# A change to a kernel

A Trainium2 kernel in Tile for eight cores. Each change is traced through the code before it is run; then its result is given, and at the end why.

## The inputs

From the reference program:

~~~python
kernel_name = 'mk_sandwich_d1_jaxref_r8_02f88b'
~~~

The reference program's inputs, by name, type and shape, before any split over the cores:

~~~text
L0_attn_x: bfloat16 [8, 512, 128]
L0_attn_W_in: bfloat16 [128, 128]
L0_attn_W_router: bfloat16 [4, 128]
L0_attn_W_kv: bfloat16 [256, 128]
L0_attn_W_beta: bfloat16 [128, 128]
L0_attn_b_beta: bfloat16 [4, 32]
L0_attn_W_q: bfloat16 [32, 128]
L0_attn_W_out: bfloat16 [128, 32]
L0_ffn_w1_w: bfloat16 [512, 128]
L0_ffn_w1_s: bfloat16 [512]
L0_ffn_w2_w: bfloat16 [512, 128]
L0_ffn_w2_s: bfloat16 [512]
L0_ffn_h1_w: bfloat16 [512, 512]
L0_ffn_h1_s: bfloat16 [512]
L0_ffn_h2_w: bfloat16 [512, 512]
L0_ffn_h2_s: bfloat16 [512]
L0_ffn_w3_w: bfloat16 [128, 512]
L0_ffn_w3_s: bfloat16 [128]
~~~

## The kernel

This version passes the check below.

~~~python
import numpy as np
import concourse.bass as bass
from concourse import mybir
from contextlib import ExitStack
dt = mybir.dt
A = mybir.AluOpType
F = mybir.ActivationFunctionType
AX = mybir.AxisListType.X
T = 512
NB = 4
NS = 32
WS = [112, 112, 112, 112, 64]
WO = [0, 112, 224, 336, 448]
NW = len(WS)
WM = max(WS)
G = 4
PC = 28
f32, f16, bf16 = dt.float32, dt.float16, dt.bfloat16
def input_shard_spec():
    return {"L0_attn_x": (("core_a", "core_b", "hbm"), None, None)}
def _const(nc, pool, name, arr):
    arr = np.ascontiguousarray(arr, dtype=np.float32)
    src = nc.inline_tensor(arr)
    t = pool.tile(list(arr.shape), f32, name=name)
    nc.gpsimd.dma_start(t[:], src[:])
    return t
def kernel(tc, ins, outs):
    nc = tc.nc
    x_in = ins["L0_attn_x"]
    g = lambda k: ins[k][:]
    V, S, PE, GP, SP = nc.vector, nc.scalar, nc.tensor, nc.gpsimd, nc.sync
    with ExitStack() as es:
        cst = es.enter_context(tc.sbuf_pool(name="cst", bufs=1))
        big = es.enter_context(tc.sbuf_pool(name="big", bufs=1))
        dram = es.enter_context(tc.tile_pool(name="dram", bufs=1, space=bass.MemoryType.DRAM))
        sps = es.enter_context(tc.psum_pool(name="sps", bufs=1))
        mps = es.enter_context(tc.psum_pool(name="mps", bufs=3))
        hps = es.enter_context(tc.psum_pool(name="hps", bufs=1))
        qps = es.enter_context(tc.psum_pool(name="qps", bufs=1))
        rps = [sps.tile([128, 512], f32, name=f"ps{k}")[:, 0:NS] for k in range(2)]
        def bank(dtype=f32):
            return mps.tile([128, 2048 // (4 if dtype == f32 else 2)], dtype, name="bank")
        p128 = np.arange(128)
        cc0 = 128
        misc = np.zeros((128, 128 + 112 + 116 + 1 + 16), np.float32)
        misc[:, 0:128] = np.eye(128)
        misc[:112, 128:240] = np.arange(112)[:, None] <= np.arange(112)[None, :]
        misc[:, 240:356] = np.arange(116)[None, :] + 1
        misc[:, 356] = p128
        misc[:, 357:373] = (np.arange(4)[None, :] < np.arange(4)[:, None]).reshape(1, 16)
        miscf = _const(nc, cst, "miscf", misc)
        ident = miscf[:, 0:128]
        iotap = miscf[:, 356:357]
        trimask = miscf[:, 357:373]
        m16 = cst.tile([128, 356], f16, name="m16")
        V.tensor_copy(m16[:], miscf[:, 0:356])
        ident16 = m16[:, 0:128]
        tri16 = m16[:, 128:240]
        iota1 = m16[:, 240:356]
        identb = cst.tile([128, 128], bf16, name="identb")
        V.tensor_copy(identb[:], ident)
        Mt = [big.tile([128, WM // 2, 2, 128], f16, name=f"M{h}") for h in range(2)]
        hist = big.tile([128, WM + 1, NS], f16, name="hist")
        histT = big.tile([128, 128, NS], f16, name="histT")
        Slast = big.tile([128, NS], f16, name="Slast")
        xres = big.tile([WM, NW, 128], bf16, name="xres")
        woT = big.tile([128, 128], f32, name="woT")
        w1s = big.tile([128, 1, 512], f16, name="w1s")
        w2s = big.tile([128, 1, 512], f16, name="w2s")
        h1s = big.tile([128, 4, 512], f16, name="h1s")
        h2s = big.tile([128, 4, 512], f16, name="h2s")
        w3s = big.tile([128, 4, 128], f16, name="w3s")
        wkvT = big.tile([128, NB, 64], bf16, name="wkvT")
        wbT = big.tile([128, 128], bf16, name="wbT")
        bb = big.tile([128, 128], bf16, name="bb")
        qtok = big.tile([WM, NW, NS], f32, name="qtok")
        smh = big.tile([WM, NW, NB], f32, name="smh")
        act = big.tile([WM, NW, NB], f16, name="act")
        uw16 = big.tile([WM, NW, NB], f16, name="uw16")
        xtok = big.tile([WM, NW, 128], f16, name="xtok")
        mine = big.tile([WM, NW, 128], bf16, name="mine")
        halfm = big.tile([128, 4], f32, name="halfm")
        neghalf = big.tile([128, 4], f32, name="neghalf")
        V.memset(halfm[:], 0.5)
        V.memset(neghalf[:], -0.5)
        scrA = [dram.tile([NB, W, 2, NS], f16, name=f"scrA{w}") for w, W in enumerate(WS)]
        scrB = [dram.tile([NB, W, 2, NS], f16, name=f"scrB{w}") for w, W in enumerate(WS)]
        hd = [dram.tile([128, 128, NS], f16, name=f"hd{k}") for k in range(2)]
        def rsqrt(pool, var, P, n, nm, eps=1e-5):
            v = pool.tile([128, n], f32, name=nm + "v")
            r = pool.tile([128, n], f32, name=nm + "r")
            V.tensor_scalar(v[0:P], var, eps, None, op0=A.add)
            GP.tensor_tensor(r[0:P], v[0:P], neghalf[0:P, 0:n], op=A.pow)
            return r
        with tc.sbuf_pool(name="pro", bufs=1) as pro:
            xs = pro.tile([128, 4, 128], bf16, name="xs")
            SP.dma_start(out=xs[:], in_=x_in[0].rearrange("(c p) d -> p c d", p=128))
            wnat = pro.tile([128, 5, 128], bf16, name="wnat")
            S.dma_start(out=wnat[:, 0], in_=g("L0_attn_W_in")[:, :])
            S.dma_start(out=wnat[:, 1:3], in_=g("L0_attn_W_kv").rearrange("(a p) d -> p a d", p=128))
            S.dma_start(out=wnat[:, 3], in_=g("L0_attn_W_beta")[:, :])
            SP.dma_start(out=wnat[0:32, 4], in_=g("L0_attn_W_q")[:, :])
            SP.dma_start(out=wnat[32:36, 4], in_=g("L0_attn_W_router")[:, :])
            wout = pro.tile([128, 32], bf16, name="wout")
            SP.dma_start(out=wout[:], in_=g("L0_attn_W_out")[:, :])
            S.dma_start(out=bb[:], in_=g("L0_attn_b_beta").rearrange("n i -> (n i)").partition_broadcast(128))
            st = pro.tile([128, 4, 6], f32, name="st")
            mv = pro.tile([128, 4, 2], f32, name="mv")
            for c in range(4):
                V.bn_stats(st[:, c], xs[:, c])
                V.bn_aggr(mv[:, c], st[:, c])
            rstd = rsqrt(pro, mv[:, :, 1], 128, 4, "rx")
            xh = pro.tile([128, 4, 128], f32, name="xh")
            pxt = bank()
            for c in range(4):
                V.tensor_scalar(xh[:, c], xs[:, c], mv[:, c, 0:1], rstd[:, c : c + 1], op0=A.subtract, op1=A.mult)
                PE.transpose(pxt[:, c * 128 : (c + 1) * 128], xh[:, c], ident)
            xhT = pro.tile([128, 512], f32, name="xhT")
            S.copy(xhT[:], pxt[:])
            winT = pro.tile([128, 128], f32, name="winT")
            wrq = pro.tile([128, 36], f32, name="wrq")
            pwt = bank(bf16)
            for a in range(4):
                PE.transpose(pwt[:, a * 128 : (a + 1) * 128], wnat[:, a], identb[:])
            PE.transpose(pwt[:, 512:548], wnat[0:36, 4], identb[0:36, 0:36])
            V.tensor_copy(winT[:], pwt[:, 0:128])
            V.tensor_scalar(wrq[:], pwt[:, 512:548], 0.5, None, op0=A.mult)
            V.tensor_scalar(
                wkvT[:].rearrange("p n k -> p (n k)"), pwt[:, 128:384], 0.5, None, op0=A.mult
            )
            V.tensor_scalar(wbT[:], pwt[:, 384:512], 0.5, None, op0=A.mult)
            wo4 = pro.tile([128, 4, 32], bf16, name="wo4")
            V.tensor_copy(wo4[:], wout[:].unsqueeze(1).to_broadcast([128, 4, 32]))
            pwo = bank(bf16)
            PE.transpose(pwo[:, 0:128], wo4[:].rearrange("p a b -> p (a b)"), identb[:])
            V.tensor_copy(woT[:], pwo[:, 0:128])
            pxp = bank()
            PE.matmul(pxp[:], winT[:], xhT[:], start=True, stop=True)
            th0 = pro.tile([128, 512], f32, name="th0")
            S.activation(th0[:], pxp[:], F.Tanh, scale=0.5)
            xp = pro.tile([128, 560], f32, name="xp")
            V.memset(xp[:, 512:560], 0.0)
            V.scalar_tensor_tensor(xp[:, 0:512], th0[:], 1.0, pxp[:], op0=A.add, op1=A.mult)
            plq = bank()
            for w in range(NW):
                PE.matmul(
                    plq[0:WM, w * 36 : w * 36 + 36], xp[:, WO[w] : WO[w] + WM], wrq[:], start=True, stop=True
                )
            lq = plq[0:WM, 0 : NW * 36].rearrange("p (w c) -> p w c", c=36)
            lg = pro.tile([WM, NW, 4], f32, name="lg")
            V.tensor_copy(lg[:], lq[:, :, 32:36])
            S.copy(qtok[:], lq[:, :, 0:32])
            for w in range(NW):
                pxk = bank()
                PE.transpose(pxk[0:WM, 0:128], xp[:, WO[w] : WO[w] + WM], ident)
                S.copy(xtok[:, w], pxk[0:WM, 0:128])
            B4 = [WM, NW, 4]
            mx = pro.tile([WM, NW], f32, name="mx")
            V.tensor_reduce(mx[:], lg[:], axis=AX, op=A.max)
            sm = pro.tile(B4, f32, name="sm")
            V.tensor_tensor(sm[:], lg[:], mx[:].unsqueeze(2).to_broadcast(B4), op=A.subtract)
            S.activation(sm[:], sm[:], F.Exp)
            sms = pro.tile([WM, NW], f32, name="sms")
            V.tensor_reduce(sms[:], sm[:], axis=AX, op=A.add)
            V.reciprocal(sms[:], sms[:])
            V.tensor_tensor(sm[:], sm[:], sms[:].unsqueeze(2).to_broadcast(B4), op=A.mult)
            V.tensor_scalar(smh[:], sm[:], 0.5, None, op0=A.mult)
            lgm = lg[:].unsqueeze(2).to_broadcast([WM, NW, 4, 4])
            lgn = lg[:].unsqueeze(3).to_broadcast([WM, NW, 4, 4])
            cmp = pro.tile([WM, NW, 4, 4], f32, name="cmp")
            eq = pro.tile([WM, NW, 4, 4], f32, name="eq")
            V.tensor_tensor(cmp[:], lgm, lgn, op=A.is_gt)
            V.tensor_tensor(eq[:], lgm, lgn, op=A.is_equal)
            eqf = eq[:].rearrange("p c n m -> p c (n m)")
            V.tensor_tensor(eqf, eqf, trimask[0:WM].unsqueeze(1).to_broadcast([WM, NW, 16]), op=A.mult)
            V.tensor_tensor(cmp[:], cmp[:], eq[:], op=A.add)
            rk = pro.tile(B4, f32, name="rk")
            V.tensor_reduce(rk[:], cmp[:], axis=AX, op=A.add)
            V.tensor_scalar(act[:], rk[:], 1.5, None, op0=A.is_lt)
            uw = pro.tile(B4, f32, name="uw")
            V.tensor_tensor(uw[:], sm[:], act[:], op=A.mult)
            V.tensor_reduce(sms[:], uw[:], axis=AX, op=A.add)
            V.tensor_scalar(sms[:], sms[:], 1e-8, None, op0=A.add)
            V.reciprocal(sms[:], sms[:])
            V.tensor_tensor(uw16[:], uw[:], sms[:].unsqueeze(2).to_broadcast(B4), op=A.mult)
        wk = es.enter_context(tc.sbuf_pool(name="wk", bufs=2))
        wk1 = es.enter_context(tc.sbuf_pool(name="wk1", bufs=1))
        rot = {
            nm: [wk1.tile([128, NS], f16, name=f"{nm}{k}") for k in range(4)] for nm in ("U", "dZ", "th", "ct")
        }
        pst = es.enter_context(tc.sbuf_pool(name="pst", bufs=1))
        V.memset(Slast[:], 0.0)
        for h in range(2):
            GP.memset(Mt[h][:], 0.0)
        win = {}
        def prep(w):
            W = WS[w]
            d = {}
            win[w] = d
            yield
            pc = bank()
            PE.matmul(pc[0:W, 0:4], tri16[0:W, 0:W], act[0:W, w], start=True, stop=True)
            pcb = bank()
            for n in range(4):
                PE.matmul(
                    pcb[:, n * W : (n + 1) * W],
                    act[0:W, w, n : n + 1].to_broadcast([W, 128]),
                    tri16[0:W, 0:W],
                    start=True,
                    stop=True,
                )
            yield
            posA = wk.tile([WM, 4], f32, name="posA")
            V.tensor_tensor(posA[0:W], pc[0:W, 0:4], act[0:W, w], op=A.mult)
            pcv = pcb[:, 0 : 4 * W].rearrange("p (n t) -> p n t", n=4)
            cm = wk.tile([1, 1], f32, name="cm")
            ci = wk.tile([1, 1], dt.int32, name="ci")
            V.tensor_reduce(cm[:], pcv[0:1, :, W - 1], axis=AX, op=A.max)
            yield
            d["ci"] = ci
            oh = wk.tile([128, 4, WM], f16, name="oh", bufs=3)
            d["oh"] = oh
            Gm = wk.tile([WM, 4, 116], f16, name="Gm")
            V.tensor_copy(ci[:], cm[:])
            V.tensor_scalar(Gm[0:W, 0, :], iota1[0:W], posA[0:W, 0:1], None, op0=A.is_equal)
            yield
            for n in range(1, 4):
                V.tensor_scalar(Gm[0:W, n, :], iota1[0:W], posA[0:W, n : n + 1], None, op0=A.is_equal)
                yield
            px = bank()
            for n in range(4):
                PE.matmul(px[:, n * 116 : n * 116 + 116], xtok[0:W, w], Gm[0:W, n], start=True, stop=True)
            V.tensor_scalar(oh[:, 0, 0:W], pcv[:, 0], iotap, None, op0=A.is_equal)
            yield
            xc = wk.tile([128, 4, 116], f16, name="xc")
            S.copy(xc[:].rearrange("p n t -> p (n t)")[:, 0:232], px[:, 0:232])
            V.tensor_scalar(oh[:, 1, 0:W], pcv[:, 1], iotap, None, op0=A.is_equal)
            pw = bank()
            for n in range(4):
                PE.matmul(pw[0:W, n : n + 1], Gm[0:W, n, 0:W], uw16[0:W, w, n : n + 1], start=True, stop=True)
            yield
            S.copy(xc[:].rearrange("p n t -> p (n t)")[:, 232:464], px[:, 232:464])
            V.tensor_scalar(oh[:, 2, 0:W], pcv[:, 2], iotap, None, op0=A.is_equal)
            yield
            V.tensor_scalar(oh[:, 3, 0:W], pcv[:, 3], iotap, None, op0=A.is_equal)
            pk = bank()
            for n in range(4):
                PE.matmul(pk[0:W, n * 64 : n * 64 + 64], xc[:, n, 0:W], wkvT[:, n], start=True, stop=True)
            yield
            kv = pk[0:W, 0:256].rearrange("p (n k j) -> p n k j", n=4, k=2)
            ksq = wk.tile([WM, 4, 32], f32, name="ksq")
            S.activation(ksq[0:W], kv[:, :, 0], F.Square)
            wc = wk.tile([WM, 4], f32, name="wc")
            V.tensor_copy(wc[0:W], pw[0:W, 0:4])
            pb = bank()
            for z in range(2):
                for n in range(4):
                    PE.matmul(
                        pb[0:W, z * 128 + n * 32 : z * 128 + n * 32 + 32],
                        xc[:, n, z : z + W],
                        wbT[:, n * 32 : n * 32 + 32],
                        start=True,
                        stop=True,
                    )
            yield
            wb = wk.tile([WM, 4, 32], f32, name="wb")
            GP.tensor_copy(wb[0:W], wc[0:W].unsqueeze(2).to_broadcast([W, 4, 32]))
            ss = wk.tile([WM, 4], f32, name="ss")
            V.tensor_reduce(ss[0:W], ksq[0:W], axis=AX, op=A.add)
            nrm = wk.tile([WM, 4], f32, name="nrm")
            GP.tensor_tensor(nrm[0:W], ss[0:W], halfm[0:W], op=A.pow)
            tA = wk.tile([WM, 4, 2, 32], f16, name="tA")
            tB = wk.tile([WM, 4, 2, 32], f16, name="tB")
            S.mul(tB[0:W, :, 0], kv[:, :, 1], -1.0)
            yield
            zb = wk.tile([WM, 2, 128], f32, name="zb")
            for z in range(2):
                V.tensor_tensor(zb[0:W, z], pb[0:W, z * 128 : z * 128 + 128], bb[0:W], op=A.add)
                yield
            S.activation(zb[0:W], zb[0:W], F.Tanh, scale=0.5)
            V.tensor_scalar(nrm[0:W], nrm[0:W], 1e-6, None, op0=A.add)
            yield
            b4 = lambda z: zb[0:W, z].rearrange("p (n i) -> p n i", n=4)
            GP.tensor_scalar(tA[0:W, :, 1], b4(0), 0.5, 0.5, op0=A.mult, op1=A.add)
            GP.tensor_scalar(b4(1), b4(1), 0.5, 0.5, op0=A.mult, op1=A.add)
            GP.tensor_tensor(tA[0:W, :, 0], b4(1), wb[0:W], op=A.mult)
            SP.dma_start(
                out=scrA[w][:].rearrange("n p q i -> p n (q i)"), in_=tA[0:W].rearrange("p n q i -> p n (q i)")
            )
            V.reciprocal(nrm[0:W], nrm[0:W])
            yield
            kn = wk.tile([WM, 4, 32], f16, name="kn")
            V.tensor_tensor(kn[0:W], kv[:, :, 0], nrm[0:W].unsqueeze(2).to_broadcast([W, 4, 32]), op=A.mult)
            yield
            S.copy(tB[0:W, :, 1], kn[0:W])
            SP.dma_start(
                out=scrB[w][:].rearrange("n p q i -> p n (q i)"), in_=tB[0:W].rearrange("p n q i -> p n (q i)")
            )
            ptk = bank(f16)
            PE.transpose(ptk[:, 0:W], kn[0:W].rearrange("p n i -> p (n i)"), ident16[0:W, 0:W])
            ptw = bank()
            PE.transpose(ptw[:, 0:W], wb[0:W].rearrange("p n i -> p (n i)"), ident[0:W, 0:W])
            yield
            kncol = wk.tile([128, WM], f16, name="kncol")
            wkcol = wk.tile([128, WM], f16, name="wkcol")
            okcol = wk.tile([128, WM], f16, name="okcol")
            wcol = wk.tile([128, WM], f32, name="wcol")
            omw = wk.tile([128, WM], f32, name="omw")
            S.mul(kncol[:, 0:W], ptk[:, 0:W], -1.0)
            yield
            S.copy(wcol[:, 0:W], ptw[:, 0:W])
            yield
            GP.memset(wkcol[:, 0:1], 0.0)
            GP.tensor_tensor(wkcol[:, 1:W], kncol[:, 1:W], wcol[:, 0 : W - 1], op=A.mult)
            GP.tensor_tensor(okcol[:, 0:W], kncol[:, 0:W], wkcol[:, 0:W], op=A.subtract)
            GP.tensor_scalar(omw[:, 0:W], wcol[:, 0:W], -1.0, 1.0, op0=A.mult, op1=A.add)
            d.update(kncol=kncol, wkcol=wkcol, okcol=okcol, wcol=wcol, omw=omw)
            d["bcb"] = wk.tile([128, WM, 2, NS], f16, name="bcb")
            d["KV"] = wk.tile([128, WM, NS], f16, name="KV")
            d["mc"] = {}
            yield
        def fetch(w, a, b):
            d = win[w]
            L = b - a
            stg = wk.tile([128, PC, 2, NS], f16, name="stg")
            d["stg", a] = stg
            for dst, src in ((stg[:, 0:L], scrB[w]), (d["bcb"][:, a:b], scrA[w])):
                for n in range(4):
                    SP.dma_start(
                        out=dst[32 * n : 32 * n + 32].rearrange("p t q i -> p (t q i)"),
                        in_=src[n, a:b].rearrange("t q i -> (t q i)").partition_broadcast(32),
                    )
        def build(w, a, b):
            d = win[w]
            L = b - a
            stg = d["stg", a]
            mc = wk.tile([128, PC, 2, NS], f16, name="mc")
            d["mc"][a] = mc
            cb = lambda c: c[:, a:b].unsqueeze(2).to_broadcast([128, L, NS])
            GP.tensor_tensor(mc[:, 0:L, 0], stg[:, 0:L, 1], cb(d["okcol"]), op=A.mult)
            GP.tensor_tensor(mc[:, 0:L, 1], stg[:, 0:L, 1], cb(d["wkcol"]), op=A.mult)
            GP.tensor_tensor(d["KV"][:, a:b], stg[:, 0:L, 0], cb(d["kncol"]), op=A.mult)
        def spread(w, a, b):
            H = WS[w] // 2
            h = 0 if a < H else 1
            mc = win[w]["mc"][a]
            for n in range(4):
                sl = slice(32 * n, 32 * n + 32)
                SP.dma_start(out=Mt[h][sl, a - h * H : b - h * H, :, sl], in_=mc[sl, 0 : b - a])
        def pieces(w, half):
            W = WS[w]
            lo, hi = (0, W // 2) if half == 0 else (W // 2, W)
            return [(a, min(a + PC, hi)) for a in range(lo, hi, PC)]
        sv = {}
        def step(w, s, last):
            d = win[w]
            W = WS[w]
            H = W // 2
            M = Mt[0][:, s] if s < H else Mt[1][:, s - H]
            bcb = d["bcb"]
            prev = sv["S1"]
            pt = rps[s % 2]
            U, dZ, th, ct = (rot[nm][s % 4][:] for nm in ("U", "dZ", "th", "ct"))
            PE.matmul(pt, ident16, d["KV"][:, s], start=True, stop=False)
            if s == 0:
                dZ0 = rot["dZ"][3][:]
                V.tensor_tensor(dZ0, prev, bcb[:, 0, 1], op=A.mult)
                PE.matmul(pt, M[:, 0], prev, start=False, stop=False)
                PE.matmul(pt, ident16, dZ0, start=False, stop=True)
            else:
                PE.matmul(pt, M[:, 0], sv["S2"], start=False, stop=False)
                PE.matmul(pt, ident16, sv["dZ"], start=False, stop=False)
                PE.matmul(pt, M[:, 1], sv["th"], start=False, stop=False)
                PE.matmul(pt, ident16, sv["ct"], start=False, stop=True)
            if s < W - 1:
                V.scalar_tensor_tensor(
                    dZ, prev, d["omw"][:, s : s + 1], bcb[:, s + 1, 1], op0=A.mult, op1=A.mult
                )
            S.activation(th, pt, F.Tanh)
            S.activation(U, prev, F.Copy, scale=d["omw"][:, s : s + 1])
            if s < W - 1:
                V.tensor_tensor(ct, th, bcb[:, s, 0], op=A.mult)
            if s == 0:
                GP.tensor_copy(hist[:, 0], prev)
            dst = Slast[:] if last else hist[:, s + 1]
            V.scalar_tensor_tensor(dst, th, d["wcol"][:, s : s + 1], U, op0=A.mult, op1=A.add)
            if last:
                GP.tensor_copy(hist[:, s + 1], Slast[:])
            sv.update(S2=prev, S1=dst, th=th, dZ=dZ, ct=ct)
        def flush(w, a, b):
            SP.dma_start(out=hd[w % 2][a:b].rearrange("q p i -> p q i"), in_=hist[:, a:b])
        def layernorm(src, dst, P, nm):
            st_ = wk.tile([128, 6], f32, name="lnst")
            mv_ = wk.tile([128, 2], f32, name="lnmv")
            V.bn_stats(st_[0:P], src)
            yield
            V.bn_aggr(mv_[0:P], st_[0:P])
            yield
            r_ = rsqrt(wk, mv_[0:P, 1:2], P, 1, "ln")
            yield
            yield
            V.tensor_scalar(dst, src, mv_[0:P, 0:1], r_[0:P], op0=A.subtract, op1=A.mult)
        def hload(w):
            SP.dma_start(out=histT[0 : WS[w] + 1], in_=hd[w % 2][0 : WS[w] + 1])
        def post(w):
            W = WS[w]
            oh = win[w]["oh"]
            prod = pst.tile([WM, NS, NB, NS], f16, name="prod")
            hf = histT[0 : W + 1].rearrange("p (n j) i -> p n j i", n=4)
            sq = qps.tile([128, 128], f32, name="sq")
            def gather(j0):
                ph = hps.tile([128, 4, NB, NS], f32, name="ph", bufs=2)
                for n in range(4):
                    PE.matmul(
                        ph[0:W, :, n], oh[0 : W + 1, n, 0:W], hf[:, n, j0 : j0 + 4], start=True, stop=True
                    )
                return ph
            ph = gather(0)
            yield
            for j0 in range(0, 32, 4):
                nx = gather(j0 + 4) if j0 < 28 else None
                for j in range(j0, j0 + 4, 2):
                    V.tensor_scalar(
                        prod[0:W, j], ph[0:W, j - j0], qtok[0:W, w, j : j + 1], None, op0=A.mult
                    )
                    S.activation(
                        prod[0:W, j + 1], ph[0:W, j + 1 - j0], F.Copy, scale=qtok[0:W, w, j + 1 : j + 2]
                    )
                    yield
                    for q in (j, j + 1):
                        PE.matmul(
                            sq[0:W],
                            ident16[0:W, 0:W],
                            prod[0:W, q].rearrange("p n i -> p (n i)"),
                            start=(q == 0),
                            stop=(q == 31),
                        )
                ph = nx
            yield
            sg = wk.tile([WM, 128], f32, name="sg")
            s2 = wk.tile([WM, 128], f32, name="s2")
            S.activation(sg[0:W], sq[0:W], F.Tanh, scale=0.5)
            S.activation(s2[0:W], sq[0:W], F.Square)
            yield
            s2v = s2[0:W].rearrange("p (n i) -> p n i", n=4)
            GP.tensor_tensor(s2v, s2v, smh[0:W, w].unsqueeze(2).to_broadcast([W, 4, 32]), op=A.mult)
            yield
            V.scalar_tensor_tensor(sg[0:W], sg[0:W], 1.0, s2[0:W], op0=A.add, op1=A.mult)
            yield
            po = bank()
            PE.transpose(po[:, 0:W], sg[0:W], ident[0:W, 0:W])
            yield
            oT = wk.tile([128, WM], f32, name="oT")
            S.copy(oT[:, 0:W], po[:, 0:W])
            yield
            py = bank()
            PE.matmul(py[0:W, 0:128], oT[:, 0:W], woT[:], start=True, stop=True)
            yield
            x1 = wk.tile([WM, 128], f32, name="x1")
            yield from layernorm(py[0:W, 0:128], x1[0:W], W, "a")
            yield
            V.tensor_tensor(x1[0:W], x1[0:W], xres[0:W, w], op=A.add)
            yield
            xh2 = wk.tile([WM, 128], f16, name="xh2")
            yield from layernorm(x1[0:W], xh2[0:W], W, "b")
            yield
            pz = bank(f16)
            PE.transpose(pz[:, 0:W], xh2[0:W], ident16[0:W, 0:W])
            yield
            z = wk.tile([128, WM], f16, name="z")
            S.copy(z[:, 0:W], pz[:, 0:W])
            yield
            p1, p2 = bank(), bank()
            for wt, pp in ((w1s, p1), (w2s, p2)):
                for m in range(4):
                    PE.matmul(
                        pp[:, m * W : (m + 1) * W], wt[:, 0, m * 128 : (m + 1) * 128], z[:, 0:W], start=True, stop=True
                    )
                yield
            sl_ = wk.tile([128, 4 * WM], f32, name="sl_")
            ha = wk.tile([128, 4 * WM], f16, name="ha")
            for m in range(0, 4, 2):
                r = slice(m * W, (m + 2) * W)
                S.activation(sl_[:, r], p1[:, r], F.Tanh, scale=0.5)
                yield
            for m in range(0, 4, 2):
                r = slice(m * W, (m + 2) * W)
                V.scalar_tensor_tensor(sl_[:, r], sl_[:, r], 1.0, p1[:, r], op0=A.add, op1=A.mult)
                yield
            for m in range(0, 4, 2):
                r = slice(m * W, (m + 2) * W)
                V.tensor_tensor(ha[:, r], sl_[:, r], p2[:, r], op=A.mult)
                yield
            for wt in (h1s, h2s):
                hb = wk.tile([128, 4 * WM], f16, name="hb")
                pp = bank()
                for m in range(4):
                    for kk in range(4):
                        PE.matmul(
                            pp[:, m * W : (m + 1) * W],
                            wt[:, kk, m * 128 : (m + 1) * 128],
                            ha[:, kk * W : (kk + 1) * W],
                            start=(kk == 0),
                            stop=(kk == 3),
                        )
                    yield
                    if m % 2:
                        r = slice((m - 1) * W, (m + 1) * W)
                        S.activation(hb[:, r], pp[:, r], F.Gelu)
                yield
                ha = hb
            pf = bank()
            for kk in range(4):
                PE.matmul(
                    pf[0:W, 0:128], ha[:, kk * W : (kk + 1) * W], w3s[:, kk], start=(kk == 0), stop=(kk == 3)
                )
            yield
            o1 = wk.tile([WM, 128], f32, name="o1")
            yield from layernorm(pf[0:W, 0:128], o1[0:W], W, "c")
            yield
            GP.tensor_tensor(mine[0:W, w], o1[0:W], x1[0:W], op=A.add)
        def ffn_weights():
            with tc.sbuf_pool(name="fw", bufs=1) as fw:
                for nm, kk, k in (("w1", 1, 512), ("w2", 1, 512), ("h1", 4, 512), ("h2", 4, 512), ("w3", 4, 128)):
                    t_ = fw.tile([128, 4, 512], bf16, name="raw", bufs=2)[:, 0:kk, 0:k]
                    SP.dma_start_transpose(out=t_, in_=g(f"L0_ffn_{nm}_w")[:, :])
                    s_ = fw.tile([128, 512], bf16, name="s_", bufs=2)[:, 0:k]
                    SP.dma_start(out=s_, in_=g(f"L0_ffn_{nm}_s").partition_broadcast(128))
                    o_ = dict(w1=w1s, w2=w2s, h1=h1s, h2=h2s, w3=w3s)[nm]
                    if o_ is w2s:
                        GP.tensor_scalar(s_, s_, 0.5, None, op0=A.mult)
                    for q in range(kk):
                        GP.tensor_tensor(o_[:, q], t_[:, q], s_, op=A.mult)
        for w in range(NW):
            SP.dma_start(out=xres[0 : WS[w], w], in_=x_in[0, WO[w] : WO[w] + WS[w]])
        V.memset(mine[:].rearrange("p w d -> p (w d)"), 0.0)
        V.memset(histT[:].rearrange("p q i -> p (q i)"), 0.0)
        def list_steps(gen, n, chunks):
            total = chunks
            done = 0
            k = 0
            for k in range(1, n + 1):
                while done < total * k / n:
                    if next(gen, "end") == "end":
                        break
                    done += 1
                yield
            for _ in gen:
                pass
        def run(*gens):
            for g_ in gens:
                for _ in g_:
                    pass
        def fill(w):
            for p in pieces(w, 1):
                fetch(w, *p)
            if w > 0:
                hload(w - 1)
            yield
            if w + 1 < NW:
                yield from prep(w + 1)
            for p in pieces(w, 1):
                build(w, *p)
                spread(w, *p)
                yield
            if w + 1 < NW:
                for p in pieces(w + 1, 0):
                    fetch(w + 1, *p)
                    build(w + 1, *p)
                    yield
            if w > 0:
                for _ in range(6 if w + 1 == NW else 0):
                    yield
                yield from post(w - 1)
        run(prep(0))
        for p in ((0, 8), (8, 28), (28, 56)):
            fetch(0, *p)
            build(0, *p)
            spread(0, *p)
        for k in range(2):
            SP.dma_start(out=hd[k][:], in_=histT[:])
        ET = mybir.EngineType
        ms = es.enter_context(ExitStack())
        ffn_weights()
        ms.enter_context(tc.manual_schedule(engines={ET.PE, ET.Activation, ET.DVE, ET.SP, ET.Pool}))
        sv.update(S1=Slast[:])
        for w in range(NW):
            W = WS[w]
            H = W // 2
            fl = list_steps(fill(w), H - 2, 34 if w == 0 else 110 if w + 1 < NW else 80)
            for s in range(H):
                if s == H - 1:
                    run(fl)
                step(w, s, s == H - 1)
                if s % 8 == 7:
                    flush(w, s - 7, s + 1)
                next(fl, None)
                if s == H - 6:
                    cnt = nc.values_load(win[w]["ci"][0:1, 0:1], min_val=0, max_val=W)
            if w + 1 < NW:
                for p in pieces(w + 1, 0):
                    spread(w + 1, *p)
            lo = H - H % 8
            flush(w, lo, H + 1)
            with ExitStack() as nest:
                for s0 in range(H, W, G):
                    nest.enter_context(tc.If(cnt > s0))
                    for s in range(s0, s0 + G):
                        step(w, s, s == s0 + G - 1)
                    flush(w, s0 + 1, s0 + G + 1)
            sv.update(S1=Slast[:], S2=None)
        ms.close()
        hload(NW - 1)
        run(post(NW - 1))
        every = pst.tile([WM, 8, NW, 128], bf16, name="every")
        with tc.collective(replica_groups=[list(range(8))], shared_outs=[every[:]], sems=1) as cc:
            (recv,) = cc.sems
            cc.remote_dma_broadcast_einops(
                every[:].rearrange("p r w d -> p r (w d)"),
                mine[:].rearrange("p w d -> p (w d)"),
                remote_sem=recv,
                repeat="R p f -> S p R f",
            )
            cc.wait_inc(recv, 16, acquire=[every[:]])
        for w in range(NW):
            (SP if w % 2 else S).dma_start(
                out=outs[0][:, WO[w] : WO[w] + WS[w]].rearrange("b p d -> p b d"), in_=every[0 : WS[w], :, w]
            )
~~~

## The check

Each version is built for the chip and then run in the instruction-level simulator with its race detector on. The run must end, and the outputs must be finite and agree with the reference within bounds. A version can fail by a data race, a semaphore race, a deadlock, NaN or inf, wrong values, a read of memory that it has not written, or a refusal by the build. The simulator fills memory that was never written with NaN and refuses most reads of bytes that still belong to an earlier tile. Tile gives a tile its slot at its first write; tiles of one tag take their slots in the order in which the code first writes them, while other ready work may be reordered; a deadlock over slots is found when the kernel is built. The race detector takes semaphore waits and drains, with what follows from them, as order. Queue order serves between TensorE's matmuls and transposes, except in the row-tile case below; on another engine it does not order a compute instruction's write after an earlier compute instruction's read, whatever the distance. It also counts as data races, when nothing orders them, two engines on one PSUM bank and 32-partition quadrant, reads included; two matmuls from different row tiles of one tiling mode into one bank and quadrant; and two Pool instructions in which different Q7 cores both read or both write the same 16 partitions, the cores being counted from each operand's start partition. A wait on an engine's compute instruction covers its earlier compute instructions. Most reads of SBUF or PSUM bytes last written under another tensor's name are refused, padding included.

## Change 1, to the kernel above

~~~diff
--- before.py
+++ after.py
@@ -9,12 +9,12 @@
 T = 512
 NB = 4
 NS = 32
-WS = [112, 112, 112, 112, 64]
-WO = [0, 112, 224, 336, 448]
+WS = [104, 104, 104, 104, 96]
+WO = [0, 104, 208, 312, 416]
 NW = len(WS)
 WM = max(WS)
 G = 4
-PC = 28
+PC = 26
 f32, f16, bf16 = dt.float32, dt.float16, dt.bfloat16
 def input_shard_spec():
     return {"L0_attn_x": (("core_a", "core_b", "hbm"), None, None)}
@@ -34,12 +34,13 @@
         big = es.enter_context(tc.sbuf_pool(name="big", bufs=1))
         dram = es.enter_context(tc.tile_pool(name="dram", bufs=1, space=bass.MemoryType.DRAM))
         sps = es.enter_context(tc.psum_pool(name="sps", bufs=1))
-        mps = es.enter_context(tc.psum_pool(name="mps", bufs=3))
+        mps = es.enter_context(tc.psum_pool(name="mps", bufs=2))
         hps = es.enter_context(tc.psum_pool(name="hps", bufs=1))
-        qps = es.enter_context(tc.psum_pool(name="qps", bufs=1))
         rps = [sps.tile([128, 512], f32, name=f"ps{k}")[:, 0:NS] for k in range(2)]
-        def bank(dtype=f32):
-            return mps.tile([128, 2048 // (4 if dtype == f32 else 2)], dtype, name="bank")
+        def bank(dtype=f32, name="bank"):
+            return mps.tile([128, 2048 // (4 if dtype == f32 else 2)], dtype, name=name)
+        def pbank(dtype=f32):
+            return bank(dtype, "pbank")
         p128 = np.arange(128)
         cc0 = 128
         misc = np.zeros((128, 128 + 112 + 116 + 1 + 16), np.float32)
@@ -198,9 +199,9 @@
             d = {}
             win[w] = d
             yield
-            pc = bank()
+            pcb = pbank()
+            pc = pcb[:, 448:452]
             PE.matmul(pc[0:W, 0:4], tri16[0:W, 0:W], act[0:W, w], start=True, stop=True)
-            pcb = bank()
             for n in range(4):
                 PE.matmul(
                     pcb[:, n * W : (n + 1) * W],
@@ -227,7 +228,7 @@
             for n in range(1, 4):
                 V.tensor_scalar(Gm[0:W, n, :], iota1[0:W], posA[0:W, n : n + 1], None, op0=A.is_equal)
                 yield
-            px = bank()
+            px = pbank()
             for n in range(4):
                 PE.matmul(px[:, n * 116 : n * 116 + 116], xtok[0:W, w], Gm[0:W, n], start=True, stop=True)
             V.tensor_scalar(oh[:, 0, 0:W], pcv[:, 0], iotap, None, op0=A.is_equal)
@@ -235,7 +236,7 @@
             xc = wk.tile([128, 4, 116], f16, name="xc")
             S.copy(xc[:].rearrange("p n t -> p (n t)")[:, 0:232], px[:, 0:232])
             V.tensor_scalar(oh[:, 1, 0:W], pcv[:, 1], iotap, None, op0=A.is_equal)
-            pw = bank()
+            pw = px[:, 464:468]
             for n in range(4):
                 PE.matmul(pw[0:W, n : n + 1], Gm[0:W, n, 0:W], uw16[0:W, w, n : n + 1], start=True, stop=True)
             yield
@@ -243,16 +244,13 @@
             V.tensor_scalar(oh[:, 2, 0:W], pcv[:, 2], iotap, None, op0=A.is_equal)
             yield
             V.tensor_scalar(oh[:, 3, 0:W], pcv[:, 3], iotap, None, op0=A.is_equal)
-            pk = bank()
+            pk = pbank()
             for n in range(4):
                 PE.matmul(pk[0:W, n * 64 : n * 64 + 64], xc[:, n, 0:W], wkvT[:, n], start=True, stop=True)
             yield
-            kv = pk[0:W, 0:256].rearrange("p (n k j) -> p n k j", n=4, k=2)
-            ksq = wk.tile([WM, 4, 32], f32, name="ksq")
-            S.activation(ksq[0:W], kv[:, :, 0], F.Square)
             wc = wk.tile([WM, 4], f32, name="wc")
             V.tensor_copy(wc[0:W], pw[0:W, 0:4])
-            pb = bank()
+            pb = pk[:, 256:512]
             for z in range(2):
                 for n in range(4):
                     PE.matmul(
@@ -263,6 +261,10 @@
                         stop=True,
                     )
             yield
+            kv = pk[0:W, 0:256].rearrange("p (n k j) -> p n k j", n=4, k=2)
+            ksq = wk.tile([WM, 4, 32], f32, name="ksq")
+            S.activation(ksq[0:W], kv[:, :, 0], F.Square)
+            yield
             wb = wk.tile([WM, 4, 32], f32, name="wb")
             GP.tensor_copy(wb[0:W], wc[0:W].unsqueeze(2).to_broadcast([W, 4, 32]))
             ss = wk.tile([WM, 4], f32, name="ss")
@@ -296,9 +298,9 @@
             SP.dma_start(
                 out=scrB[w][:].rearrange("n p q i -> p n (q i)"), in_=tB[0:W].rearrange("p n q i -> p n (q i)")
             )
-            ptk = bank(f16)
+            ptk = pbank(f16)
             PE.transpose(ptk[:, 0:W], kn[0:W].rearrange("p n i -> p (n i)"), ident16[0:W, 0:W])
-            ptw = bank()
+            ptw = pbank()
             PE.transpose(ptw[:, 0:W], wb[0:W].rearrange("p n i -> p (n i)"), ident[0:W, 0:W])
             yield
             kncol = wk.tile([128, WM], f16, name="kncol")
@@ -318,6 +320,7 @@
             d["bcb"] = wk.tile([128, WM, 2, NS], f16, name="bcb")
             d["KV"] = wk.tile([128, WM, NS], f16, name="KV")
             d["mc"] = {}
+            d["ready"] = True
             yield
         def fetch(w, a, b):
             d = win[w]
@@ -337,9 +340,15 @@
             mc = wk.tile([128, PC, 2, NS], f16, name="mc")
             d["mc"][a] = mc
             cb = lambda c: c[:, a:b].unsqueeze(2).to_broadcast([128, L, NS])
+            GP.tensor_tensor(d["KV"][:, a:b], stg[:, 0:L, 0], cb(d["kncol"]), op=A.mult)
+            yield from idle(3)
+            GP.tensor_tensor(mc[:, 0:L, 1], stg[:, 0:L, 1], cb(d["wkcol"]), op=A.mult)
+            yield from idle(3)
             GP.tensor_tensor(mc[:, 0:L, 0], stg[:, 0:L, 1], cb(d["okcol"]), op=A.mult)
-            GP.tensor_tensor(mc[:, 0:L, 1], stg[:, 0:L, 1], cb(d["wkcol"]), op=A.mult)
-            GP.tensor_tensor(d["KV"][:, a:b], stg[:, 0:L, 0], cb(d["kncol"]), op=A.mult)
+            yield from idle(3)
+        def idle(n):
+            for _ in range(n):
+                yield
         def spread(w, a, b):
             H = WS[w] // 2
             h = 0 if a < H else 1
@@ -381,11 +390,11 @@
             if s < W - 1:
                 V.tensor_tensor(ct, th, bcb[:, s, 0], op=A.mult)
             if s == 0:
-                GP.tensor_copy(hist[:, 0], prev)
-            dst = Slast[:] if last else hist[:, s + 1]
+                S.copy(hist[:, 0], prev)
+            dst = hist[:, s + 1]
             V.scalar_tensor_tensor(dst, th, d["wcol"][:, s : s + 1], U, op0=A.mult, op1=A.add)
             if last:
-                GP.tensor_copy(hist[:, s + 1], Slast[:])
+                V.scalar_tensor_tensor(Slast[:], th, d["wcol"][:, s : s + 1], U, op0=A.mult, op1=A.add)
             sv.update(S2=prev, S1=dst, th=th, dZ=dZ, ct=ct)
         def flush(w, a, b):
             SP.dma_start(out=hd[w % 2][a:b].rearrange("q p i -> p q i"), in_=hist[:, a:b])
@@ -405,9 +414,9 @@
         def post(w):
             W = WS[w]
             oh = win[w]["oh"]
-            prod = pst.tile([WM, NS, NB, NS], f16, name="prod")
+            prod = [pst.tile([WM, NS // 2, NB, NS], f16, name=f"prod{k}") for k in range(2)]
             hf = histT[0 : W + 1].rearrange("p (n j) i -> p n j i", n=4)
-            sq = qps.tile([128, 128], f32, name="sq")
+            sq = bank()[:, 0:128]
             def gather(j0):
                 ph = hps.tile([128, 4, NB, NS], f32, name="ph", bufs=2)
                 for n in range(4):
@@ -415,41 +424,47 @@
                         ph[0:W, :, n], oh[0 : W + 1, n, 0:W], hf[:, n, j0 : j0 + 4], start=True, stop=True
                     )
                 return ph
-            ph = gather(0)
-            yield
-            for j0 in range(0, 32, 4):
-                nx = gather(j0 + 4) if j0 < 28 else None
-                for j in range(j0, j0 + 4, 2):
-                    V.tensor_scalar(
-                        prod[0:W, j], ph[0:W, j - j0], qtok[0:W, w, j : j + 1], None, op0=A.mult
-                    )
-                    S.activation(
-                        prod[0:W, j + 1], ph[0:W, j + 1 - j0], F.Copy, scale=qtok[0:W, w, j + 1 : j + 2]
-                    )
+            def accum(q):
+                PE.matmul(
+                    sq[0:W],
+                    ident16[0:W, 0:W],
+                    prod[(q % 8) // 4][0:W, q // 8 * 4 + q % 4].rearrange("p n i -> p (n i)"),
+                    start=(q == 0),
+                    stop=(q == 31),
+                )
+            for j0 in range(0, 32, 8):
+                pa = gather(j0)
+                yield
+                pb = gather(j0 + 4)
+                for q in range(5):
+                    if q < 4:
+                        j = j0 + q
+                        V.tensor_scalar(
+                            prod[0][0:W, j0 // 2 + q], pa[0:W, q], qtok[0:W, w, j : j + 1], None, op0=A.mult
+                        )
                     yield
-                    for q in (j, j + 1):
-                        PE.matmul(
-                            sq[0:W],
-                            ident16[0:W, 0:W],
-                            prod[0:W, q].rearrange("p n i -> p (n i)"),
-                            start=(q == 0),
-                            stop=(q == 31),
+                    if q < 4:
+                        accum(j0 + q)
+                    if q > 0:
+                        accum(j0 + 3 + q)
+                    if q < 4:
+                        j = j0 + 4 + q
+                        S.activation(
+                            prod[1][0:W, j0 // 2 + q], pb[0:W, q], F.Copy, scale=qtok[0:W, w, j : j + 1]
                         )
-                ph = nx
             yield
             sg = wk.tile([WM, 128], f32, name="sg")
             s2 = wk.tile([WM, 128], f32, name="s2")
-            S.activation(sg[0:W], sq[0:W], F.Tanh, scale=0.5)
             S.activation(s2[0:W], sq[0:W], F.Square)
-            yield
             s2v = s2[0:W].rearrange("p (n i) -> p n i", n=4)
             GP.tensor_tensor(s2v, s2v, smh[0:W, w].unsqueeze(2).to_broadcast([W, 4, 32]), op=A.mult)
             yield
+            S.activation(sg[0:W], sq[0:W], F.Tanh, scale=0.5)
+            yield from idle(2)
             V.scalar_tensor_tensor(sg[0:W], sg[0:W], 1.0, s2[0:W], op0=A.add, op1=A.mult)
             yield
             po = bank()
             PE.transpose(po[:, 0:W], sg[0:W], ident[0:W, 0:W])
-            yield
             oT = wk.tile([128, WM], f32, name="oT")
             S.copy(oT[:, 0:W], po[:, 0:W])
             yield
@@ -458,39 +473,35 @@
             yield
             x1 = wk.tile([WM, 128], f32, name="x1")
             yield from layernorm(py[0:W, 0:128], x1[0:W], W, "a")
-            yield
-            V.tensor_tensor(x1[0:W], x1[0:W], xres[0:W, w], op=A.add)
-            yield
+            GP.tensor_tensor(x1[0:W], x1[0:W], xres[0:W, w], op=A.add)
+            yield from idle(2)
             xh2 = wk.tile([WM, 128], f16, name="xh2")
             yield from layernorm(x1[0:W], xh2[0:W], W, "b")
             yield
             pz = bank(f16)
             PE.transpose(pz[:, 0:W], xh2[0:W], ident16[0:W, 0:W])
-            yield
             z = wk.tile([128, WM], f16, name="z")
             S.copy(z[:, 0:W], pz[:, 0:W])
             yield
             p1, p2 = bank(), bank()
+            sl_ = wk.tile([128, 4 * WM], f32, name="sl_")
+            ha = wk.tile([128, 4 * WM], f16, name="ha")
+            rr = [slice(m * W, (m + 2) * W) for m in (0, 2)]
             for wt, pp in ((w1s, p1), (w2s, p2)):
                 for m in range(4):
                     PE.matmul(
                         pp[:, m * W : (m + 1) * W], wt[:, 0, m * 128 : (m + 1) * 128], z[:, 0:W], start=True, stop=True
                     )
                 yield
-            sl_ = wk.tile([128, 4 * WM], f32, name="sl_")
-            ha = wk.tile([128, 4 * WM], f16, name="ha")
-            for m in range(0, 4, 2):
-                r = slice(m * W, (m + 2) * W)
-                S.activation(sl_[:, r], p1[:, r], F.Tanh, scale=0.5)
-                yield
-            for m in range(0, 4, 2):
-                r = slice(m * W, (m + 2) * W)
-                V.scalar_tensor_tensor(sl_[:, r], sl_[:, r], 1.0, p1[:, r], op0=A.add, op1=A.mult)
-                yield
-            for m in range(0, 4, 2):
-                r = slice(m * W, (m + 2) * W)
-                V.tensor_tensor(ha[:, r], sl_[:, r], p2[:, r], op=A.mult)
-                yield
+                S.activation(sl_[:, rr[wt is w2s]], p1[:, rr[wt is w2s]], F.Tanh, scale=0.5)
+            V.scalar_tensor_tensor(sl_[:, rr[0]], sl_[:, rr[0]], 1.0, p1[:, rr[0]], op0=A.add, op1=A.mult)
+            yield
+            V.scalar_tensor_tensor(sl_[:, rr[1]], sl_[:, rr[1]], 1.0, p1[:, rr[1]], op0=A.add, op1=A.mult)
+            yield
+            V.tensor_tensor(ha[:, rr[0]], sl_[:, rr[0]], p2[:, rr[0]], op=A.mult)
+            yield
+            V.tensor_tensor(ha[:, rr[1]], sl_[:, rr[1]], p2[:, rr[1]], op=A.mult)
+            yield
             for wt in (h1s, h2s):
                 hb = wk.tile([128, 4 * WM], f16, name="hb")
                 pp = bank()
@@ -505,10 +516,9 @@
                         )
                     yield
                     if m % 2:
-                        r = slice((m - 1) * W, (m + 1) * W)
-                        S.activation(hb[:, r], pp[:, r], F.Gelu)
-                yield
+                        S.activation(hb[:, rr[m // 2]], pp[:, rr[m // 2]], F.Gelu)
                 ha = hb
+            yield
             pf = bank()
             for kk in range(4):
                 PE.matmul(
@@ -517,7 +527,6 @@
             yield
             o1 = wk.tile([WM, 128], f32, name="o1")
             yield from layernorm(pf[0:W, 0:128], o1[0:W], W, "c")
-            yield
             GP.tensor_tensor(mine[0:W, w], o1[0:W], x1[0:W], op=A.add)
         def ffn_weights():
             with tc.sbuf_pool(name="fw", bufs=1) as fw:
@@ -535,47 +544,36 @@
             SP.dma_start(out=xres[0 : WS[w], w], in_=x_in[0, WO[w] : WO[w] + WS[w]])
         V.memset(mine[:].rearrange("p w d -> p (w d)"), 0.0)
         V.memset(histT[:].rearrange("p q i -> p (q i)"), 0.0)
-        def list_steps(gen, n, chunks):
-            total = chunks
-            done = 0
-            k = 0
-            for k in range(1, n + 1):
-                while done < total * k / n:
-                    if next(gen, "end") == "end":
-                        break
-                    done += 1
-                yield
-            for _ in gen:
-                pass
         def run(*gens):
             for g_ in gens:
                 for _ in g_:
                     pass
-        def fill(w):
+        def load2(w):
             for p in pieces(w, 1):
                 fetch(w, *p)
-            if w > 0:
-                hload(w - 1)
-            yield
-            if w + 1 < NW:
-                yield from prep(w + 1)
+            yield from idle(5)
             for p in pieces(w, 1):
-                build(w, *p)
+                yield from build(w, *p)
                 spread(w, *p)
+        def load1(w):
+            for p in pieces(w, 0):
+                fetch(w, *p)
+            yield from idle(5)
+            for p in pieces(w, 0):
+                yield from build(w, *p)
+        def loads(w):
+            yield from load2(w)
+            while w + 1 < NW and not win.get(w + 1, {}).get("ready"):
                 yield
             if w + 1 < NW:
-                for p in pieces(w + 1, 0):
-                    fetch(w + 1, *p)
-                    build(w + 1, *p)
-                    yield
-            if w > 0:
-                for _ in range(6 if w + 1 == NW else 0):
-                    yield
-                yield from post(w - 1)
+                yield from load1(w + 1)
+        def delayed(n, gen):
+            yield from idle(n)
+            yield from gen
         run(prep(0))
-        for p in ((0, 8), (8, 28), (28, 56)):
+        for p in ((0, 8), (8, 30), (30, 52)):
             fetch(0, *p)
-            build(0, *p)
+            run(build(0, *p))
             spread(0, *p)
         for k in range(2):
             SP.dma_start(out=hd[k][:], in_=histT[:])
@@ -584,17 +582,24 @@
         ffn_weights()
         ms.enter_context(tc.manual_schedule(engines={ET.PE, ET.Activation, ET.DVE, ET.SP, ET.Pool}))
         sv.update(S1=Slast[:])
+        gens = []
         for w in range(NW):
             W = WS[w]
             H = W // 2
-            fl = list_steps(fill(w), H - 2, 34 if w == 0 else 110 if w + 1 < NW else 80)
+            must = [loads(w)]
+            if w + 1 < NW:
+                must.append(prep(w + 1))
+            gens += must
+            if w > 0:
+                gens.append(delayed(13, post(w - 1)))
             for s in range(H):
                 if s == H - 1:
-                    run(fl)
+                    for g_ in must:
+                        run(g_)
                 step(w, s, s == H - 1)
                 if s % 8 == 7:
                     flush(w, s - 7, s + 1)
-                next(fl, None)
+                gens = [g_ for g_ in gens if next(g_, 0) is None]
                 if s == H - 6:
                     cnt = nc.values_load(win[w]["ci"][0:1, 0:1], min_val=0, max_val=W)
             if w + 1 < NW:
@@ -607,10 +612,11 @@
                     nest.enter_context(tc.If(cnt > s0))
                     for s in range(s0, s0 + G):
                         step(w, s, s == s0 + G - 1)
-                    flush(w, s0 + 1, s0 + G + 1)
             sv.update(S1=Slast[:], S2=None)
+            flush(w, H + 1, W + 1)
+            hload(w)
         ms.close()
-        hload(NW - 1)
+        run(*gens)
         run(post(NW - 1))
         every = pst.tile([WM, 8, NW, 128], bf16, name="every")
         with tc.collective(replica_groups=[list(range(8))], shared_outs=[every[:]], sems=1) as cc:
~~~

### Trace

1. The diff in order.
 - `WS`, `WO`, `PC`: windows become 104×4 and 96 (sum 512), WM is 104, and pieces hold 26 steps.
 - PSUM pools: `mps` gets two tags (`bank`, `pbank`) with 2 slots each, and `qps` goes.
 - `prep`: `pc` moves into `pcb[:, 448:452]`, `pw` into `px[:, 464:468]`, `pb` into `pk[:, 256:512]`. A `ready` key is added.
 - `build` becomes a generator with `idle`.
 - `step`: `dst` is always `hist[:, s + 1]`. `Slast` gets its own VectorE write, and `hist[:, 0]` is copied by ScalarE.
 - `post`: `prod` is split in two, `sq` is a `bank` tile, and work is reordered.
 - Driver: generators `load2`, `load1`, `loads`, `delayed`, and a list `gens` that outlives a window.
 - The conditional `flush(w, s0 + 1, s0 + G + 1)` is removed. `flush(w, H + 1, W + 1)` and `hload(w)` now follow every window, unconditionally.

2. PSUM total. `ps0` and `ps1` take 2 banks, `bank` 2, `pbank` 2. `ph` is 4·4·32·4 = 2048 bytes, with 2 buffers, so 2. The sum is 8 of 8, which fits.

3. Do the shared banks overlap in columns? `pcb` uses 4·104 = 416 columns, below 448. `px` uses 464, and `pw` starts there and ends at 468. `pk` uses 256, and `pb` uses z·128+n·32+32, at most 256 more. Every matmul in them is `start=True, stop=True`, so a cleared written-bit harms no partial sum. Same-bank use by two engines lies within one tile and is serialised by Tile.

4. Slots of `pbank` in `prep`. `pcb` takes slot 0 and `px` slot 1. `pk` needs `pcb` free, and its last read, `V.tensor_scalar(oh[:, 3, 0:W], pcv[:, 3] ...)`, is written just before. `ptk` needs `px`, last read by `V.tensor_copy(wc...)`, which is earlier. `ptw` needs `pk`, last read in `kn`, also earlier. No cycle.

5. Can two `post` generators lock the `bank` slots? The yields of `post` are 24 in the gather loop, 25 after it, 35 after layernorm a, 41 after b, 43 at `z`, 49 after `ha`, 57 after h2, 59 at `pf`, and 63 at the end. With the delay of 13, yield k falls at s = 12+k. A window of 52 reaches 39, and yield k ≥ 40 falls at s = k−40 of the next window. The next `post` starts at s = 13 and first writes `sq` at s = 15. By then the older one has written its second `pp` (s = 14), and its first `pp` had its last Gelu read at s = 14. `sq` therefore gets a free slot. `pf` is written at s = 19, and the second `pp` was last read at s = 18. The older `post` ends at s = 24. `po` then takes the slot of `pf`, and `py` that of `sq`. No cycle. Creating the `sq` tile before the second `pp` does not matter, since the slot comes at the first write.

6. Does `run(g_)` on `loads` spin for ever in `while ... not win.get(w + 1, {}).get("ready")`? `prep` sets `ready` just before its 23rd yield, at s = 22. `load2` takes 5+18 = 23 trips, and `load1` 23 more, about 46. Both are over before s = 51. In the last window the loop is skipped by `w + 1 < NW`. This ends.

7. `stg` and `mc` have 2 slots. Each half has two pieces (52 = 26+26; 48 = 26+22), fetched together and then built, and the earlier half's pieces are built and spread before. Window 0 runs pieces (0,8), (8,30), (30,52), each at most 22 ≤ 26, in sequence. Fine. `oh` has 3 buffers and live windows w−1, w, w+1, so it is enough.

8. `histT` has one buffer. `post(w)` gathers from it at s = 13 to about 33 of window w+1, and the next `hload` comes at that window's end. Every gather is issued before the overwrite, and Tile sees both accesses.

9. The carried state: at `s == H - 1` both `hist[:, H]` and `Slast` are written from the same `th` and `U`. The first conditional step uses `sv["S1"]` = `hist[:, H]`, and each conditional group ends by writing `Slast`. After the window S1 is `Slast`, right whether or not a group ran.

10. Who writes the bytes that `flush(w, H + 1, W + 1)` reads? For w = 0 it reads `hist[:, 53:105]`. The only writers of `hist` are `S.copy(hist[:, 0], prev)` and the `dst = hist[:, s + 1]` write in `step`. The unconditional loop covers s = 0..51, that is columns 0..52. Columns 53..104 come only from steps 52..103, nested under `tc.If(cnt > s0)` with s0 = 52, 56, ..., 100. Group s0 writes columns s0+1..s0+4.

11. Which groups run? `cnt` comes from `ci`, the maximum over four experts of the running count at t = W−1. `act` is `rk < 1.5`, so two of four experts are chosen per token, 208 choices over 104 tokens, a mean of 52 each. Columns 101..104 would need cnt > 100, one expert chosen by nearly every token of the window, on every core. For example, cnt = 62 runs s0 = 52, 56, 60 and writes columns up to 64, leaving 65..104 untouched.

12. Is there an earlier fill of `hist`? The memsets are on `halfm`, `neghalf`, `xp`, `Slast`, `Mt`, `wkcol`, `mine` and `histT`. None touches `hist`. The zeros in `hd` come from `histT` and covered exactly this hole while the flush sat inside the If. The new flush overwrites those zeros with `hist` bytes never written. At window 0 there is no older window to leave finite data either.

13. Consequence: the DMA reads never-written SBUF (NaN in the simulator) and stores it in `hd[0]`, and `hload(0)` puts it in `histT` rows 65..104. The gather `oh[0 : W + 1, n, 0:W]` against `hf` contracts over all 105 rows, and zero times NaN is NaN, so the one-hot does not mask it. The outputs would be spoiled even if the DMA read itself were let through.

14. Forecast. Steps 2 to 9 show no build refusal or slot cycle. The fault of steps 10 to 13 is met at the end of window 0, before any `post`, and holds on every schedule for any ordinary routing. Its first form is the flush's read of `hist` columns that no step wrote, and NaN in results is its follow-on.

Verdict before the run: it reads memory that it has not written, or goes out of bounds (chance of passing: 5 in 100).

### Result

The version read memory that it had not written, or went out of bounds.

~~~text
concourse.bass_interp.WorkerFailure: Worker process crashed during simulation: 1 (exit code 1), 2 (exit code 1), 3 (exit code 1), 4 (exit code 1), 5 (exit code 1), 6 (exit code 1), 7 (exit code 1), 8 (exit code 1)
Worker 1 raised RuntimeError: Attempt to read data for sbuf tensor hist_122 (id: 11) accessed memory that's partially uninitialized
(The other workers' errors are in this exception's `raised`, and on stderr.)
~~~

## Trying a fix

Steps 10 to 12 found this fault: worker 1's refused read of hist_122 fits `flush(w, H + 1, W + 1)`, columns 53..104 at w = 0, of which skipped groups write none. The repair can define those bytes; one zero fill of `hist` keeps the single unconditional flush.

~~~diff
--- before.py
+++ after.py
@@ -545,4 +545,5 @@
         V.memset(mine[:].rearrange("p w d -> p (w d)"), 0.0)
         V.memset(histT[:].rearrange("p q i -> p (q i)"), 0.0)
+        V.memset(hist[:].rearrange("p q i -> p (q i)"), 0.0)
         def run(*gens):
             for g_ in gens:
~~~

The memset covers all 105 columns before any step, so skipped groups leave zeros at w = 0 and finite older states later; the one-hot multiplies both by zero. No space, PSUM or slot is added, and Tile orders the fill before the writes of `step`. The remaining risk is a race or wrong value in the reordered `post` or in the flush after the If arms, which the early crash could have hidden. Chance of passing: 83 in 100.

The patched version passed the check.

The pass confirms that defined columns of `hist` close the refused read and that no second fault shows in the simulator; the patched version was not run on a chip. The patch cures the fault: skipped columns are zero at window 0 and finite later. It gives up no part of the change, and the only order that it adds is the fill before the first writes and flushes of `hist`. No other place shows the slip.

## Why change 1 failed

The rule comes from the check's text: a version can fail by a read of memory that it has not written, here the flush's read of `hist`. In the passing kernel `flush(w, s0 + 1, s0 + G + 1)` stood inside the arm, so skipped rows of `hd` kept the zeros from `histT` or, from w = 2 on, possibly finite rows of an older window, since `hd[w % 2]` is reused.

On a chip the skipped columns hold leftover bits. If they form an fp16 NaN or infinity, zero times it spoils the gather's sum over all 105 rows, so harm depends on the leftovers (not run).

The trace in hindsight. Steps 10 to 12 decided it. The recount agrees: 208 choices over four experts give a mean of 52, a `cnt` of 62 runs arms 52, 56 and 60 and fills up to column 64, `post` has 63 yields, and `prep` reaches `ready` just before its 23rd. The value 62 in step 11 was an example; the real count is not printed. The result settles that the checker stops at the read of `hist` itself, so the NaN of step 13 was never reached. The pass of the patched version supports steps 2 to 9 on slots and banks in the simulator.

To carry over. When a store of a buffer moves out of a runtime-conditional arm and covers the whole range, check that every column has an unconditional writer before it on the path where all arms are skipped, since the check refuses the store's read of unwritten bytes, and a one-hot matmul does not mask NaN.
